# A change to a kernel

A Trainium2 kernel in Tile for eight cores. Each change is traced through the code before it is run; then its result is given, and at the end why.

## The inputs

From the reference program:

~~~python
kernel_name = 'mk_prb_d1_jaxref_r8_f12407'
~~~

The reference program's inputs, by name, type and shape, before any split over the cores:

~~~text
L0_attn_x: bfloat16 [16, 256, 128]
L0_attn_a_log: bfloat16 [128, 16]
L0_attn_b: bfloat16 [128, 16]
L0_attn_c: bfloat16 [128, 16]
L0_attn_dt_w: bfloat16 [128, 128]
L0_attn_dt_b: bfloat16 [128]
L0_attn_conv_w: bfloat16 [128, 1, 3]
L0_attn_conv_b: bfloat16 [128]
L0_ffn_ln_g: bfloat16 [128]
L0_ffn_ln_b: bfloat16 [128]
L0_ffn_Wq: bfloat16 [128, 1024]
L0_ffn_Wk: bfloat16 [128, 1024]
L0_ffn_Wv: bfloat16 [128, 1024]
L0_ffn_q_scale: bfloat16 [16, 1, 64]
L0_ffn_k_scale: bfloat16 [16, 1, 64]
L0_ffn_Wo: bfloat16 [1024, 128]
L0_ffn_gate_w: bfloat16 [128, 8]
L0_ffn_gate_b: bfloat16 [8]
L0_ffn_w1: bfloat16 [8, 128, 512]
L0_ffn_b1: bfloat16 [8, 512]
L0_ffn_w2: bfloat16 [8, 512, 128]
L0_ffn_b2: bfloat16 [8, 128]
~~~

## The kernel

This version passes the check below.

~~~python
import concourse.bass as bass
import concourse.tile as tile
from concourse import mybir
F32 = mybir.dt.float32
BF16 = mybir.dt.bfloat16
ACT = mybir.ActivationFunctionType
ALU = mybir.AluOpType
AX = mybir.AxisListType
NB = 4
HP = 8
NE = 8
FK = 4
DS = 16
LIMIT = 60.0
def input_shard_spec():
    return {"L0_attn_x": (("core_a", "core_b", "hbm"), None, None)}
def kernel(tc, ins, outs):
    nc = tc.nc
    out = outs[0]
    x = ins["L0_attn_x"]
    P = 128
    with (
        tc.sbuf_pool(name="const", bufs=1) as cp,
        tc.sbuf_pool(name="work", bufs=2) as wp,
        tc.psum_pool(name="psS", bufs=2) as psS,
        tc.psum_pool(name="psM", bufs=2) as psM,
        tc.psum_pool(name="psX", bufs=1) as psX,
        tc.psum_pool(name="psY", bufs=1) as psY,
    ):
        def ct(name, shape, dt=BF16):
            return cp.tile(shape, dt, name=name)
        def pm(name, shape, dt=F32):
            return psM.tile(shape, dt, name=name, tag="mm")
        def px(name, shape, dt=F32):
            return psX.tile(shape, dt, name=name, tag="x")
        def after(later, *earlier):
            for e in earlier:
                tc.add_manual_dep(later.ins, e.ins.name, mybir.DependencyInfo(
                    mybir.DependencyClass.NoSync, mybir.DependencyReason.DATA), reason="order on one engine")
        nc.scalar.preload_act_table_set("natural_log_exp_and_others")
        x_sb = ct("x_sb", [P, NB, P])
        nc.sync.dma_start(out=x_sb[:], in_=x.rearrange("b (h p) d -> p (b h) d", p=P))
        wq = ct("wq", [P, 1024])
        wk = ct("wk", [P, 1024])
        wv = ct("wv", [P, 1024])
        cols = ct("cols", [P, 4])
        nc.scalar.dma_start(out=cols[:, 0:1], in_=ins["L0_ffn_ln_g"][:].unsqueeze(1))
        nc.sync.dma_start(out=cols[:, 1:2], in_=ins["L0_ffn_ln_b"][:].unsqueeze(1))
        nc.scalar.dma_start(out=wq[:], in_=ins["L0_ffn_Wq"][:, :])
        nc.scalar.dma_start(out=wk[:], in_=ins["L0_ffn_Wk"][:, :])
        cw = ct("cw", [P, 3])
        nc.sync.dma_start(out=cw[:], in_=ins["L0_attn_conv_w"].rearrange("c o k -> c (o k)"))
        dtw = ct("dtw", [P, P])
        nc.sync.dma_start(out=dtw[:], in_=ins["L0_attn_dt_w"][:, :])
        nc.sync.dma_start(out=cols[:, 3:4], in_=ins["L0_attn_conv_b"][:].unsqueeze(1))
        nc.sync.dma_start(out=cols[:, 2:3], in_=ins["L0_attn_dt_b"][:].unsqueeze(1))
        nc.sync.dma_start(out=wv[:], in_=ins["L0_ffn_Wv"][:, :])
        abc = ct("abc", [P, 3, DS])
        for i, n in enumerate(["L0_attn_a_log", "L0_attn_b", "L0_attn_c"]):
            nc.sync.dma_start(out=abc[:, i, :], in_=ins[n][:, :])
        qk8 = ct("qk8", [HP, 2, P])
        nc.sync.dma_start(out=qk8[:, 0, :], in_=ins["L0_ffn_q_scale"].rearrange("(k h) o d -> k (h o d)", h=2))
        nc.sync.dma_start(out=qk8[:, 1, :], in_=ins["L0_ffn_k_scale"].rearrange("(k h) o d -> k (h o d)", h=2))
        ident = ct("ident", [P, P])
        nc.gpsimd.memset(ident[:], 0.0)
        nc.gpsimd.affine_select(out=ident[:], in_=ident[:], compare_op=ALU.not_equal, fill=1.0, base=0,
                                pattern=[[-1, P]], channel_multiplier=1)
        wz = ct("wz", [P, 512])
        nc.vector.memset(wz[:], 0.0)
        wps = px("wps", [P, 512])
        for i in range(11):
            nc.tensor.matmul(out=wps[:], lhsT=wz[:, 0:P], rhs=wz[:], start=True, stop=True)
        eps = ct("eps", [P, 3], F32)
        nc.vector.memset(eps[:, 0:1], 1e-5)
        nc.vector.memset(eps[:, 1:2], 1e-10)
        nc.vector.memset(eps[:, 2:3], 1e-12)
        xnT = ct("xnT", [P, 2, 258])
        nc.gpsimd.memset(xnT[:, :, 0:258:257], 0.0)
        blk = ct("blk", [P, 64])
        nc.gpsimd.memset(blk[:], 0.0)
        for half in range(2):
            nc.gpsimd.memset(blk[64 * half:64 * half + 64, 32 + half:33 + half], 1.0)
        def stats(src, mv, js, tag):
            for j in js:
                st = wp.tile([P, 6], F32, name="st" + tag, bufs=4)
                nc.vector.bn_stats(out=st[:], in_=src[:, j, :])
                nc.vector.bn_aggr(out=mv[:, j, :], in_=st[:])
        def rsqrt(dst, src, scale, bias):
            return (nc.scalar.activation(out=dst, in_=src, func=ACT.Ln, scale=scale, bias=bias),
                    nc.scalar.activation(out=dst, in_=dst, func=ACT.Exp, scale=-0.5))
        mv = ct("mv", [P, NB, 2], F32)
        stats(x_sb, mv, range(NB), "a")
        r2 = ct("r2", [P, NB], F32)
        r2_done = rsqrt(r2[:], mv[:, :, 1], 1.0 + 1e-5, eps[:, 1:2])[1]
        r1 = ct("r1", [P, NB], F32)
        after(rsqrt(r1[:], mv[:, :, 1], 1.0, eps[:, 0:1])[0], r2_done)
        gbf = ct("gbf", [P, 4], F32)
        nc.scalar.copy(out=gbf[:, 0:2], in_=cols[:, 0:2])
        hn = ct("hn", [P, NB, P])
        xn = ct("xn", [P, NB, P])
        hT = ct("hT", [P, NB * P])
        tp = pm("tp", [P, NB, P], BF16)
        for j in range(NB):
            nc.vector.tensor_scalar(out=hn[:, j, :], in0=x_sb[:, j, :], scalar1=mv[:, j, 0:1], scalar2=r2[:, j:j + 1],
                                    op0=ALU.subtract, op1=ALU.mult)
            tr = nc.tensor.transpose(tp[:, j, :], hn[:, j, :], ident[:])
        for j in range(4):
            after(nc.tensor.matmul(out=wps[:], lhsT=wz[:, 0:P], rhs=wz[:], start=True, stop=True), tr)
        rbc = ct("rbc", [P, HP, 2, 512])
        GR = ((0, 1, 2, 3), (4, 5, 6, 7))
        raw = ct("raw", [P, HP, 2, 512])
        va = ct("va", [P, NB, 16, 65])
        pqs, sqs, sss, pvs = {}, {}, {}, {}
        last_rbc = [None]
        def project(hp):
            pq = pqs[hp] = psS.tile([P, 2, 512], F32, name="S", tag="S")
            for qk, w in enumerate((wq, wk)):
                nc.tensor.matmul(out=pq[:, qk, :], lhsT=w[:, hp * P:(hp + 1) * P], rhs=hT[:], start=True, stop=True)
        def keep(hp):
            if hp == 5:
                nc.vector.tensor_copy(out=raw[:, hp], in_=pqs[hp][:])
            else:
                nc.scalar.copy(out=raw[:, hp], in_=pqs[hp][:])
        def square(hp):
            sq = sqs[hp] = wp.tile([P, 2, 512], BF16, name="sq", bufs=4)
            if hp == 4:
                for qk in range(2):
                    nc.gpsimd.tensor_tensor(out=sq[:, qk, :], in0=raw[:, hp, qk, :], in1=raw[:, hp, qk, :], op=ALU.mult)
            else:
                nc.vector.tensor_tensor(out=sq[:], in0=raw[:, hp], in1=raw[:, hp], op=ALU.mult)
        def sums(g, hps):
            if g not in sss:
                sss[g] = px("ss", [P, 512])
            for hp in hps:
                for qk in range(2):
                    c = 32 * (2 * (hp % 2) + qk)
                    m = 32 - 2 * (hp // 2)
                    nc.tensor.matmul(out=sss[g][c:c + 32, :], lhsT=blk[:, m:m + 32], rhs=sqs[hp][:, qk, :],
                                     start=(hp < GR[g][0] + 2), stop=(hp >= GR[g][-1] - 1), tile_position=(0, c))
        def norms(g):
            rl = wp.tile([P, 512], F32, name="rl")
            rn = wp.tile([P, 512], BF16, name="rn")
            nc.scalar.activation(out=rl[:], in_=sss[g][:], func=ACT.Ln, bias=eps[:, 2:3])
            nc.scalar.activation(out=rn[:], in_=rl[:], func=ACT.Exp, scale=-0.5)
            for hp in GR[g]:
                for qk in range(2):
                    r0 = 32 * (2 * (hp % 2) + qk) + 2 * (hp // 2)
                    last_rbc[0] = nc.sync.dma_start(out=rbc[:, hp, qk, :], in_=rn[r0:r0 + 2, :].unsqueeze(1).broadcast_to([2, 64, 512]))
        def values(k):
            pv = pvs[k] = psS.tile([P, 2, 512], F32, name="S", tag="S")
            for half in range(2):
                nc.tensor.matmul(out=pv[:, half, :], lhsT=hT[:, k * P:(k + 1) * P],
                                 rhs=wv[:, half * 512:(half + 1) * 512], start=True, stop=True)
        def keep_values(k):
            src = pvs[k][:].rearrange("p a (h d) -> p (a h) d", d=64)
            if k % 2:
                nc.scalar.copy(out=va[:, k, :, 0:64], in_=src)
            else:
                nc.vector.tensor_copy(out=va[:, k, :, 0:64], in_=src)
        qT = raw[:, :, 0, :]
        kT = raw[:, :, 1, :]
        def normed(hp):
            nc.vector.scalar_tensor_tensor(out=qT[:, hp, :], in0=qT[:, hp, :], scalar=ccol[:, hp:hp + 1],
                                           in1=rbc[:, hp, 0, :], op0=ALU.mult, op1=ALU.mult)
            nc.vector.tensor_tensor(out=kT[:, hp, :], in0=kT[:, hp, :], in1=rbc[:, hp, 1, :], op=ALU.mult)
        c8 = ct("c8", [HP, P])
        ccol = ct("ccol", [P, HP], F32)
        cwf = ct("cwf", [P, 3], F32)
        dcw = ct("dcw", [P, 3, P])
        xf = ct("xf", [P, 512])
        dwT = ct("dwT", [P, P])
        dt_ = ct("dt_", [P, 512], F32)
        u = ct("u", [P, 512], F32)
        sp = ct("sp", [P, DS], F32)
        spm = ct("spm", [P, DS], F32)
        wbc = ct("wbc", [P, DS], F32)
        dg = ct("dg", [P, DS, P])
        def dgs(a, b):
            for d in range(a, b):
                nc.gpsimd.tensor_scalar(out=dg[:, d, :], in0=ident[:], scalar1=wbc[:, d:d + 1], scalar2=None, op0=ALU.mult)
        ET = mybir.EngineType
        with tc.manual_schedule(engines={ET.PE, ET.Activation, ET.DVE, ET.Pool}):
            nc.vector.tensor_scalar(out=hT[:], in0=tp[:].rearrange("p k c -> p (k c)"), scalar1=gbf[:, 0:1], scalar2=gbf[:, 1:2],
                                    op0=ALU.mult, op1=ALU.add)
            nc.gpsimd.tensor_copy(out=gbf[:, 2:4], in_=cols[:, 2:4])
            nc.gpsimd.tensor_copy(out=cwf[:], in_=cw[:])
            nc.gpsimd.memset(va[:, :, :, 64:65], 1.0)
            nc.gpsimd.tensor_tensor(out=wbc[:], in0=abc[:, 1, :], in1=abc[:, 2, :], op=ALU.mult)
            project(0)
            project(1)
            tp2 = pm("tp2", [P, NB, P], BF16)
            for j in range(NB):
                nc.vector.tensor_scalar(out=xn[:, j, :], in0=x_sb[:, j, :], scalar1=mv[:, j, 0:1], scalar2=r1[:, j:j + 1],
                                        op0=ALU.subtract, op1=ALU.mult)
                nc.tensor.transpose(tp2[:, j, :], xn[:, j, :], ident[:])
            keep(0)
            nc.vector.scalar_tensor_tensor(out=c8[:], in0=qk8[:, 0, :], scalar=10.0, in1=qk8[:, 1, :], op0=ALU.mult, op1=ALU.mult)
            for k in range(3):
                nc.vector.tensor_scalar(out=dcw[:, k, :], in0=ident[:], scalar1=cwf[:, k:k + 1], scalar2=None, op0=ALU.mult)
            cps = pm("cps", [P, HP], BF16)
            nc.tensor.transpose(cps[:], c8[:], ident[0:HP, 0:HP])
            square(0)
            keep(1)
            project(2)
            nc.vector.tensor_copy(out=xnT[:, :, 1:257], in_=tp2[:].rearrange("p (b n) c -> p b (n c)", b=2))
            dwp = pm("dwp", [P, P], BF16)
            nc.tensor.transpose(dwp[:], dtw[:], ident[:])
            square(1)
            keep(2)
            project(3)
            xc = pm("xc", [P, 2, 256])
            for k in range(3):
                nc.tensor.matmul(out=xc[:], lhsT=dcw[:, k, :], rhs=xnT[:, :, k:k + 256], start=(k == 0), stop=(k == 2))
            sums(0, (0, 1))
            nc.vector.tensor_copy(out=ccol[:], in_=cps[:])
            nc.vector.tensor_copy(out=dwT[:], in_=dwp[:])
            nc.vector.scalar_tensor_tensor(out=sp[:], in0=abc[:, 0, :], scalar=-1.0, in1=abc[:, 0, :], op0=ALU.mult, op1=ALU.min)
            square(2)
            keep(3)
            project(4)
            nc.scalar.activation(out=xf[:], in_=xc[:].rearrange("p b t -> p (b t)"), func=ACT.Identity, bias=gbf[:, 3:4])
            square(3)
            sums(0, (2, 3))
            zp = pm("zp", [P, 512])
            nc.tensor.matmul(out=zp[:], lhsT=dwT[:], rhs=xf[:], start=True, stop=True)
            nc.vector.tensor_scalar(out=dt_[:], in0=zp[:], scalar1=gbf[:, 2:3], scalar2=-40.0, op0=ALU.add, op1=ALU.max)
            project(5)
            keep(4)
            norms(0)
            keep(5)
            dgs(0, 9)
            square(4)
            project(6)
            values(0)
            square(5)
            keep(6)
            project(7)
            square(6)
            nc.scalar.activation(out=dt_[:], in_=dt_[:], func=ACT.Exp, scale=-1.0)
            keep_values(0)
            keep(7)
            sums(1, (4, 5))
            nc.scalar.activation(out=dt_[:], in_=dt_[:], func=ACT.Ln, bias=1.0)
            square(7)
            values(1)
            sums(1, (6, 7))
            normed(0)
            nc.scalar.activation(out=dt_[:], in_=dt_[:], func=ACT.Exp, scale=-1.0)
            dgs(9, 13)
            nc.vector.tensor_scalar(out=dt_[:], in0=dt_[:], scalar1=0.1 - 0.001, scalar2=0.001, op0=ALU.mult, op1=ALU.add)
            nc.scalar.activation(out=sp[:], in_=sp[:], func=ACT.Exp)
            nc.scalar.activation(out=sp[:], in_=sp[:], func=ACT.Ln, bias=1.0)
            norms(1)
            nc.gpsimd.tensor_tensor(out=u[:], in0=dt_[:], in1=xf[:], op=ALU.mult)
            nc.gpsimd.memset(dt_[:].rearrange("p (b t) -> p b t", b=2)[:, :, 0:1], 1e34)
            nc.gpsimd.tensor_scalar(out=spm[:], in0=abc[:, 0, :], scalar1=0.0, scalar2=None, op0=ALU.max)
            nc.gpsimd.tensor_tensor(out=sp[:], in0=sp[:], in1=spm[:], op=ALU.add)
            nc.gpsimd.tensor_scalar(out=sp[:], in0=sp[:], scalar1=1e-30, scalar2=-1.0, op0=ALU.max, op1=ALU.mult)
            dgs(13, 16)
            values(2)
            keep_values(1)
            keep_values(2)
            values(3)
            keep_values(3)
        def late(*a, **k):
            after(nc.sync.dma_start(*a, **k), last_rbc[0])
        x_pj = ct("x_pj", [P, NB, P])
        late(out=x_pj[:], in_=x.rearrange("b (q j) d -> (b q) j d", j=NB))
        lnb_bc = ct("lnb_bc", [P, P])
        late(out=lnb_bc[:], in_=ins["L0_ffn_ln_b"][:].unsqueeze(0).broadcast_to([P, P]))
        wo = ct("wo", [P, HP, P])
        late(out=wo[:], in_=ins["L0_ffn_Wo"].rearrange("(k p) d -> p k d", p=P))
        gw = ct("gw", [P, NE])
        late(out=gw[:], in_=ins["L0_ffn_gate_w"][:, :])
        gb = ct("gb", [P, NE])
        late(out=gb[:], in_=ins["L0_ffn_gate_b"][:].unsqueeze(0).broadcast_to([P, NE]))
        b1t = ct("b1t", [NE, 512])
        late(out=b1t[:], in_=ins["L0_ffn_b1"][:, :])
        b2t = ct("b2t", [NE, P])
        late(out=b2t[:], in_=ins["L0_ffn_b2"][:, :])
        w1 = ct("w1", [P, NE, 512])
        w2 = ct("w2", [P, NE, FK, P])
        for e in range(0, NE, 4):
            late(out=w1[:, e:e + 4, :], in_=ins["L0_ffn_w1"][e:e + 4].rearrange("e d f -> d e f"))
            late(out=w2[:, e:e + 4], in_=ins["L0_ffn_w2"][e:e + 4].rearrange("e (p k) d -> p e k d", k=FK))
        lng_bc = ct("lng_bc", [P, P])
        late(out=lng_bc[:], in_=ins["L0_ffn_ln_g"][:].unsqueeze(0).broadcast_to([P, P]))
        o_sb = ct("o_sb", [P, NB, 1024])
        oT = ct("oT", [P, HP, 512])
        dA = ct("dA", [P, DS, 512], F32)
        def logits(u):
            hp, b = divmod(u, 2)
            S = Ss[u] = psS.tile([P, 2, 512], F32, name="S", tag="S")
            t0 = b * 256
            for c, k, w in ((0, 0, 256), (256, 128, 128)):
                for h in range(2):
                    s = slice(64 * h, 64 * h + 64)
                    nc.tensor.matmul(out=S[:, h, c:c + w], lhsT=kT[s, hp, t0 + k:t0 + k + 128],
                                     rhs=qT[s, hp, t0 + k:t0 + k + w], start=True, stop=True)
        def probs(u):
            pT = pTs[u] = wp.tile([P, 2, 384], BF16, name="pT", bufs=6)
            nc.scalar.activation(out=pT[:], in_=Ss.pop(u)[:, :, 0:384], func=ACT.Exp)
        def causal(u):
            v = pTs[u][:].rearrange("p h (n c) -> p h n c", c=128)[:, :, 0:3:2, :]
            nc.gpsimd.affine_select(out=v, in_=v, compare_op=ALU.is_ge, fill=0.0, base=0,
                                    pattern=[[0, 2], [0, 2], [1, 128]], channel_multiplier=-1)
        def heads_out(u):
            hp, b = divmod(u, 2)
            pT = pTs.pop(u)
            av = avs[u] = pm("av", [P, 2, 2, 65])
            for h in range(2):
                hh = 2 * hp + h
                nc.tensor.matmul(out=av[:, 0, h, :], lhsT=pT[:, h, 0:128], rhs=va[:, 2 * b, hh, :], start=True, stop=True)
                nc.tensor.matmul(out=av[:, 1, h, :], lhsT=pT[:, h, 128:256], rhs=va[:, 2 * b, hh, :], start=True, stop=False)
                nc.tensor.matmul(out=av[:, 1, h, :], lhsT=pT[:, h, 256:384], rhs=va[:, 2 * b + 1, hh, :], start=False, stop=True)
        def heads_norm(u):
            hp, b = divmod(u, 2)
            av = avs.pop(u)
            rc = wp.tile([P, 2, 2, 1], F32, name="rc", bufs=3)
            nc.vector.reciprocal(out=rc[:], in_=av[:, :, :, 64:65])
            ov = o_sb[:, 2 * b:2 * b + 2, hp * P:(hp + 1) * P].rearrange("p n (h d) -> p n h d", h=2)
            nc.vector.tensor_tensor(out=ov, in0=av[:, :, :, 0:64], in1=rc[:].broadcast_to([P, 2, 2, 64]), op=ALU.mult)
        def flip(hp):
            to = tos[hp] = pm("to", [P, 4, P], BF16)
            for k in range(NB):
                nc.tensor.transpose(to[:, k, :], o_sb[:, k, hp * P:(hp + 1) * P], ident[:])
        def keep_flip(hp):
            nc.vector.tensor_copy(out=oT[:, hp, :], in_=tos.pop(hp)[:].rearrange("p k c -> p (k c)"))
        Ss, pTs, avs, tos, s_ds = {}, {}, {}, {}, {}
        wop = px("wop", [P, NB, P])
        yacc = psY.tile([P, NB, P], F32, name="yacc", tag="y")
        def wo_acc(hp):
            for j in range(NB):
                nc.tensor.matmul(out=wop[:, j, :], lhsT=oT[:, hp, j:512:NB], rhs=wo[:, hp, :],
                                 start=(hp == 0 and j == 0), stop=(hp == HP - 1), skip_group_check=True)
        def decay(d):
            nc.scalar.activation(out=dA[:, d, :], in_=dt_[:], func=ACT.Exp, scale=sp[:, d:d + 1])
        def scan(d):
            s_ds[d] = wp.tile([P, 512], BF16, name="s_d", bufs=8)
            return nc.vector.tensor_tensor_scan(out=s_ds[d][:], data0=dA[:, d, :], data1=u[:], initial=0.0,
                                                op0=ALU.mult, op1=ALU.add)
        def collect(d):
            for j in range(NB):
                nc.tensor.matmul(out=yacc[:, j, :], lhsT=s_ds[d][:, j:512:NB], rhs=dg[:, d, :], start=False,
                                 stop=(d == DS - 1), skip_group_check=True)
        def warm(n):
            wps = psS.tile([P, 2, 512], F32, name="S", tag="S")
            for _ in range(n):
                nc.tensor.matmul(out=wps[:, 0, :], lhsT=wz[:, 0:P], rhs=wz[:], start=True, stop=True)
        b1c = ct("b1c", [P, FK, NE], F32)
        mv2 = ct("mv2", [P, NB, 2], F32)
        r3 = ct("r3", [P, NB], F32)
        mr = ct("mr", [P, NB, 1], F32)
        h2n = [ct(f"h2n{j}", [P, P]) for j in range(NB)]
        h2T = ct("h2T", [P, 512])
        NU = 2 * HP
        NORMED = {0: 4, 2: 5, 5: 6, 8: 7}
        SCANS = {3: 0, 7: 1, 11: 2, 15: 3, 17: 4}
        DECAYS = {1: (2,), 3: (3,), 5: (4,), 7: (5,), 9: (6,), 11: (7,), 13: (8,), 15: (9, 10, 11, 12, 13, 14, 15)}
        with tc.manual_schedule(engines={ET.PE, ET.Activation, ET.DVE, ET.Pool}):
            decay(0)
            logits(0)
            decay(1)
            for hp in (1, 2, 3):
                normed(hp)
            for s in range(NU + 4):
                if s + 1 < NU:
                    logits(s + 1)
                if s < NU:
                    probs(s)
                    causal(s)
                for d in DECAYS.get(s, ()):
                    decay(d)
                if 0 <= s - 2 < NU:
                    heads_out(s - 2)
                    heads_norm(s - 2)
                if s % 2 == 0 and s >= 4:
                    flip((s - 4) // 2)
                    keep_flip((s - 4) // 2)
                if s % 2 and s >= 5:
                    wo_acc((s - 5) // 2)
                if s in NORMED:
                    normed(NORMED[s])
                if s == 6:
                    nc.tensor.matmul(out=yacc[:].rearrange("p k c -> p (k c)"), lhsT=ident[:],
                                     rhs=x_pj[:].rearrange("p k c -> p (k c)"), start=True, stop=False, skip_group_check=True)
                    nc.tensor.matmul(out=yacc[:], lhsT=ident[:], rhs=lnb_bc[:].unsqueeze(1).broadcast_to([P, NB, P]),
                                     start=False, stop=False, skip_group_check=True)
                if s - 2 in SCANS and s >= 9:
                    collect(SCANS[s - 2])
                if s == 8:
                    collect(SCANS[3])
                if s in SCANS:
                    scan(SCANS[s])
                if s == NU + 2:
                    b1ps = pm("b1ps", [P, FK, NE], BF16)
                    for f in range(FK):
                        nc.tensor.transpose(b1ps[:, f, :], b1t[:, f:512:FK], ident[0:NE, 0:NE])
                    nc.vector.tensor_copy(out=b1c[:], in_=b1ps[:])
            warm(9)
            for j in range(NB):
                st = wp.tile([P, 6], F32, name="stb", bufs=4)
                nc.vector.bn_stats(out=st[:], in_=wop[:, j, :])
                nc.vector.bn_aggr(out=mv2[:, j, :], in_=st[:])
            rsqrt(r3[:], mv2[:, :, 1], 1.0, eps[:, 0:1])
            nc.vector.scalar_tensor_tensor(out=mr[:], in0=mv2[:, :, 0:1], scalar=-1.0, in1=r3[:].unsqueeze(2), op0=ALU.mult, op1=ALU.mult)
            tp3 = pm("tp3", [P, NB, P], BF16)
            for j in (0, 2, 1, 3):
                if j < 2:
                    nc.vector.tensor_scalar(out=h2n[j][:], in0=wop[:, j, :], scalar1=mv2[:, j, 0:1], scalar2=r3[:, j:j + 1],
                                            op0=ALU.subtract, op1=ALU.mult)
                else:
                    nc.scalar.activation(out=h2n[j][:], in_=wop[:, j, :], func=ACT.Identity, scale=r3[:, j:j + 1], bias=mr[:, j, :])
                nc.tensor.transpose(tp3[:, j, :], h2n[j][:], ident[:])
            table = nc.scalar.preload_act_table_set("gelu_apprx_tanh_and_others")
            warm(3)
            nc.vector.tensor_scalar(out=h2T[:], in0=tp3[:].rearrange("p k c -> p (k c)"), scalar1=gbf[:, 0:1], scalar2=gbf[:, 1:2],
                                    op0=ALU.mult, op1=ALU.add)
        with tc.manual_schedule(engines={mybir.EngineType.PE}):
            banks = [psS.tile([P, 2, 512], F32, name="S", tag="S") for _ in range(2)]
            bank = [banks[i // 2][:, i % 2, :] for i in range(4)]
            hid, po, mos, gelus = {}, {}, {}, []
            def up(i):
                nc.tensor.matmul(out=bank[i % 4], lhsT=w1[:, i // FK, i % FK:512:FK], rhs=h2T[:], start=True, stop=True)
            def gelu(i):
                e, f = divmod(i, FK)
                if f == 0:
                    hid[e] = wp.tile([P, FK, 512], BF16, name="hid")
                gelus.append(nc.scalar.activation(out=hid[e][:, f, :], in_=bank[i % 4], func=ACT.Gelu_apprx_tanh, bias=b1c[:, f, e:e + 1]))
                after(gelus[-1], table)
            def down(i):
                e, f = divmod(i, FK)
                if f == 0:
                    po[e] = pm("po", [P, NB, P])
                for j in range(NB):
                    nc.tensor.matmul(out=po[e][:, j, :], lhsT=hid[e][:, f, j * P:(j + 1) * P], rhs=w2[:, e, f, :],
                                     start=(f == 0 and j == 0), stop=(f == FK - 1), skip_group_check=True)
            up(0)
            up(1)
            gp = px("gp", [P, NB, NE])
            for j in range(NB):
                nc.tensor.matmul(out=gp[:, j, :], lhsT=h2T[:, j * P:(j + 1) * P], rhs=gw[:], start=True, stop=True)
            up(2)
            gm = ct("gm", [P, NB, 1], F32)
            gs = ct("gs", [P, NB, NE], F32)
            nc.vector.tensor_tensor(out=gs[:], in0=gp[:], in1=gb[:].unsqueeze(1).broadcast_to([P, NB, NE]), op=ALU.add)
            nc.vector.tensor_reduce(out=gm[:], in_=gs[:], axis=AX.X, op=ALU.max)
            nc.vector.tensor_tensor(out=gs[:], in0=gs[:], in1=gm[:].broadcast_to([P, NB, NE]), op=ALU.subtract)
            gexp = nc.scalar.activation(out=gs[:], in_=gs[:], func=ACT.Tanh, scale=0.5)
            after(gexp, table)
            gden = ct("gden", [P, NB, NE], F32)
            nc.vector.tensor_scalar(out=gden[:], in0=gs[:], scalar1=-1.0, scalar2=1.0, op0=ALU.mult, op1=ALU.add)
            nc.vector.reciprocal(out=gden[:], in_=gden[:])
            nc.vector.scalar_tensor_tensor(out=gs[:], in0=gs[:], scalar=1.0, in1=gden[:], op0=ALU.add, op1=ALU.mult)
            nc.vector.tensor_reduce(out=gm[:], in_=gs[:], axis=AX.X, op=ALU.add)
            nc.vector.reciprocal(out=gm[:], in_=gm[:])
            nc.vector.tensor_tensor(out=gs[:], in0=gs[:], in1=gm[:].broadcast_to([P, NB, NE]), op=ALU.mult)
            gsb = ct("gsb", [P, NB, NE])
            gate_done = nc.vector.tensor_copy(out=gsb[:], in_=gs[:])
            cm = ct("cm", [HP, 1])
            nc.vector.tensor_reduce(out=cm[:], in_=c8[:], axis=AX.X, op=ALU.max, apply_absolute_value=True)
            cmx = ct("cmx", [1, 1], F32)
            flag = ct("flag", [1, 1], mybir.dt.int32)
            acc = [ct(f"acc{i}", [P, NB, P], F32) for i in range(2)]
            fin = ct("fin", [P, NB, P], F32)
            late_scans = list(range(len(SCANS), DS))
            when = {min(NE * FK - 1, int(6 + 2.5 * n)): d for n, d in enumerate(late_scans)}
            for i in range(NE * FK + 1):
                if i < NE * FK:
                    gelu(i)
                if i + 3 < NE * FK:
                    up(i + 3)
                if i >= 1:
                    down(i - 1)
                    e, f = divmod(i - 1, FK)
                    if f == FK - 1:
                        if e == NE - 1:
                            for j in range(NB):
                                nc.vector.scalar_tensor_tensor(out=fin[:, j, :], in0=po[e][:, j, :], scalar=gs[:, j, e:e + 1],
                                                               in1=acc[(e - 1) % 2][:, j, :], op0=ALU.mult, op1=ALU.add)
                        elif e == NE - 2:
                            for j in range(NB):
                                nc.vector.scalar_tensor_tensor(out=acc[e % 2][:, j, :], in0=po[e][:, j, :], scalar=gs[:, j, e:e + 1],
                                                               in1=acc[(e - 1) % 2][:, j, :], op0=ALU.mult, op1=ALU.add)
                        elif e == 0:
                            mo = wp.tile([P, NB, P], F32, name="mo", bufs=3)
                            nc.vector.tensor_tensor(out=mo[:], in0=po[e][:], in1=gs[:, :, e:e + 1].broadcast_to([P, NB, P]), op=ALU.mult)
                            mo0 = mo
                        else:
                            mo = wp.tile([P, NB, P], F32, name="mo", bufs=3)
                            nc.vector.tensor_tensor(out=mo[:], in0=po[e][:], in1=gs[:, :, e:e + 1].broadcast_to([P, NB, P]), op=ALU.mult)
                            nc.gpsimd.tensor_tensor(out=acc[e % 2][:], in0=mo0[:] if e == 1 else acc[(e - 1) % 2][:], in1=mo[:], op=ALU.add)
                if i == 8:
                    gtp = px("gtp", [NE, NB, P], BF16)
                    for j in range(NB):
                        nc.tensor.transpose(gtp[:, j, :], gsb[:, j, :], ident[:])
                    gsT = ct("gsT", [NE, NB, P])
                    nc.vector.tensor_copy(out=gsT[:], in_=gtp[:])
                if i == 10:
                    b2s = px("b2s", [P, NB, P])
                    for j in range(NB):
                        nc.tensor.matmul(out=b2s[:, j, :], lhsT=gsT[:, j, :], rhs=b2t[:], start=True, stop=True)
                    nc.vector.tensor_tensor(out=acc[1][:], in0=b2s[:], in1=acc[1][:], op=ALU.add)
                if i == 16:
                    cmp_ = px("cmp_", [1, HP], BF16)
                    nc.tensor.transpose(cmp_[:], cm[:], ident[0:HP, 0:HP])
                    nc.vector.tensor_reduce(out=cmx[:], in_=cmp_[:], axis=AX.X, op=ALU.max)
                    nc.vector.tensor_scalar(out=flag[:], in0=cmx[:], scalar1=LIMIT, scalar2=None, op0=ALU.is_gt)
                if i in (1, 4, 6, 9, 11, 14, 16, 18, 21, 23, 25) and late_scans:
                    after(scan(late_scans.pop(0)), gate_done)
                if i in when:
                    collect(when[i])
        table = nc.scalar.preload_act_table_set("abs_reciprocal_sqrt_and_small")
        after(table, *gelus)
        mv3 = ct("mv3", [P, NB, 2], F32)
        r4 = ct("r4", [P, NB], F32)
        res = [ct(f"res{i}", [P, 2 * P]) for i in range(2)]
        every = [ct(f"every{i}", [P, 8, 2 * P]) for i in range(2)]
        def last_sum(table):
            for i in range(2):
                js = (2 * i, 2 * i + 1)
                stats(fin, mv3, js, "c")
                ars = nc.scalar.activation(out=r4[:, js[0]:js[1] + 1], in_=mv3[:, js[0]:js[1] + 1, 1], func=ACT.Abs_reciprocal_sqrt, bias=eps[:, 0:1])
                if table is not None:
                    after(ars, table)
                for j in js:
                    nc.vector.scalar_tensor_tensor(out=fin[:, j, :], in0=fin[:, j, :], scalar=mv3[:, j, 0:1], in1=lng_bc[:],
                                                   op0=ALU.subtract, op1=ALU.mult)
                for j in js:
                    nc.vector.scalar_tensor_tensor(out=res[i][:, (j % 2) * P:(j % 2) * P + P], in0=fin[:, j, :], scalar=r4[:, j:j + 1],
                                                   in1=yacc[:, j, :], op0=ALU.mult, op1=ALU.add)
        last_sum(table)
        ov = out.rearrange("(r b) (q j) d -> (b q) r j d", r=8, j=NB)
        def gather():
            with tc.collective(replica_groups=[list(range(8))], shared_outs=[e[:] for e in every], sems=2) as cc:
                for i in range(2):
                    cc.remote_dma_broadcast_einops(every[i][:], res[i][:], remote_sem=cc.sems[i], repeat="R p f -> S p R f")
                for i in range(2):
                    cc.wait_inc(cc.sems[i], 16, acquire=[every[i][:]])
            for i in range(2):
                for h in range(2):
                    nc.sync.dma_start(out=ov[:, 4 * h:4 * h + 4, 2 * i:2 * i + 2, :],
                                      in_=every[i][:].rearrange("p r (j d) -> p r j d", j=2)[:, 4 * h:4 * h + 4])
        gather()
        def again():
            for hp in range(HP):
                for b in range(2):
                    t0 = b * 256
                    S = psS.tile([P, 2, 512], F32, name="S", tag="S")
                    for h in range(2):
                        s = slice(64 * h, 64 * h + 64)
                        for n in range(2):
                            w = 128 * (n + 1)
                            nc.tensor.matmul(out=S[:, h, 256 * n:256 * n + w], lhsT=qT[s, hp, t0 + 128 * n:t0 + 128 * n + 128],
                                             rhs=kT[s, hp, t0:t0 + w], start=True, stop=True)
                    lg = dA[:, 2 * b:2 * b + 2, :].rearrange("p h (n c) -> p (h n) c", n=2)
                    pr = rbc[:, b, :, :].rearrange("p h (n c) -> p (h n) c", n=2)
                    for h in range(2):
                        nc.vector.tensor_copy(out=lg[:, 2 * h, 0:128], in_=S[:, h, 0:128])
                        nc.vector.memset(lg[:, 2 * h, 128:256], -1e9)
                        nc.vector.tensor_copy(out=lg[:, 2 * h + 1, :], in_=S[:, h, 256:512])
                        for n in range(2):
                            v = lg[:, 2 * h + n, 128 * n:128 * n + 128]
                            nc.gpsimd.affine_select(out=v, in_=v, compare_op=ALU.is_ge, fill=-1e9, base=0,
                                                    pattern=[[-1, 128]], channel_multiplier=1)
                    rm = wp.tile([P, 4, 1], F32, name="rm")
                    nc.vector.tensor_reduce(out=rm[:], in_=lg, axis=AX.X, op=ALU.max)
                    nc.vector.tensor_tensor(out=lg, in0=lg, in1=rm[:].broadcast_to([P, 4, 256]), op=ALU.subtract)
                    nc.scalar.activation(out=lg, in_=lg, func=ACT.Exp)
                    nc.vector.tensor_reduce(out=rm[:], in_=lg, axis=AX.X, op=ALU.add)
                    nc.vector.reciprocal(out=rm[:], in_=rm[:])
                    nc.vector.tensor_tensor(out=pr, in0=lg, in1=rm[:].broadcast_to([P, 4, 256]), op=ALU.mult)
                    pt = pm("pt", [P, 2, 3, P], BF16)
                    for h in range(2):
                        for c, (n, k) in enumerate(((0, 0), (1, 0), (1, 1))):
                            nc.tensor.transpose(pt[:, h, c, :], pr[:, 2 * h + n, 128 * k:128 * k + 128], ident[:])
                    ps = rbc[:, 2 + b, :, 0:384].rearrange("p h (c t) -> p h c t", c=3)
                    nc.vector.tensor_copy(out=ps, in_=pt[:])
                    av = pm("av", [P, 2, 2, 64])
                    for h in range(2):
                        hh = 2 * hp + h
                        nc.tensor.matmul(out=av[:, 0, h, :], lhsT=ps[:, h, 0, :], rhs=va[:, 2 * b, hh, 0:64], start=True, stop=True)
                        nc.tensor.matmul(out=av[:, 1, h, :], lhsT=ps[:, h, 1, :], rhs=va[:, 2 * b, hh, 0:64], start=True, stop=False)
                        nc.tensor.matmul(out=av[:, 1, h, :], lhsT=ps[:, h, 2, :], rhs=va[:, 2 * b + 1, hh, 0:64], start=False, stop=True)
                    nc.vector.tensor_copy(out=o_sb[:, 2 * b:2 * b + 2, hp * P:(hp + 1) * P],
                                          in_=av[:].rearrange("p n h d -> p n (h d)"))
                flip(hp)
                keep_flip(hp)
            wo2 = pm("wo2", [P, NB, P])
            for hp in range(HP):
                for j in range(NB):
                    nc.tensor.matmul(out=wo2[:, j, :], lhsT=oT[:, hp, j:512:NB], rhs=wo[:, hp, :],
                                     start=(hp == 0 and j == 0), stop=(hp == HP - 1), skip_group_check=True)
            stats(wo2, mv2, range(NB), "d")
            rsqrt(r3[:], mv2[:, :, 1], 1.0, eps[:, 0:1])
            tp4 = pm("tp4", [P, NB, P], BF16)
            for j in range(NB):
                nc.vector.tensor_scalar(out=h2n[j][:], in0=wo2[:, j, :], scalar1=mv2[:, j, 0:1], scalar2=r3[:, j:j + 1],
                                        op0=ALU.subtract, op1=ALU.mult)
                nc.tensor.transpose(tp4[:, j, :], h2n[j][:], ident[:])
            nc.vector.tensor_scalar(out=h2T[:], in0=tp4[:].rearrange("p k c -> p (k c)"), scalar1=gbf[:, 0:1], scalar2=gbf[:, 1:2],
                                    op0=ALU.mult, op1=ALU.add)
            g2 = pm("g2", [P, NB, NE])
            for j in range(NB):
                nc.tensor.matmul(out=g2[:, j, :], lhsT=h2T[:, j * P:(j + 1) * P], rhs=gw[:], start=True, stop=True)
            nc.vector.tensor_tensor(out=gs[:], in0=g2[:], in1=gb[:].unsqueeze(1).broadcast_to([P, NB, NE]), op=ALU.add)
            nc.vector.tensor_reduce(out=gm[:], in_=gs[:], axis=AX.X, op=ALU.max)
            nc.vector.tensor_tensor(out=gs[:], in0=gs[:], in1=gm[:].broadcast_to([P, NB, NE]), op=ALU.subtract)
            nc.scalar.activation(out=gs[:], in_=gs[:], func=ACT.Exp)
            nc.vector.tensor_reduce(out=gm[:], in_=gs[:], axis=AX.X, op=ALU.add)
            nc.vector.reciprocal(out=gm[:], in_=gm[:])
            nc.vector.tensor_tensor(out=gs[:], in0=gs[:], in1=gm[:].broadcast_to([P, NB, NE]), op=ALU.mult)
            nc.vector.tensor_copy(out=gsb[:], in_=gs[:])
            gt2 = pm("gt2", [NE, NB, P], BF16)
            for j in range(NB):
                nc.tensor.transpose(gt2[:, j, :], gsb[:, j, :], ident[:])
            nc.vector.tensor_copy(out=gsT[:], in_=gt2[:])
            b2p = pm("b2p", [P, NB, P])
            for j in range(NB):
                nc.tensor.matmul(out=b2p[:, j, :], lhsT=gsT[:, j, :], rhs=b2t[:], start=True, stop=True)
            nc.vector.tensor_copy(out=fin[:], in_=b2p[:])
            for e in range(NE):
                hd = wp.tile([P, FK, 512], BF16, name="hid")
                for f in range(FK):
                    up2 = psS.tile([P, 2, 512], F32, name="S", tag="S")
                    nc.tensor.matmul(out=up2[:, 0, :], lhsT=w1[:, e, f:512:FK], rhs=h2T[:], start=True, stop=True)
                    nc.scalar.activation(out=hd[:, f, :], in_=up2[:, 0, :], func=ACT.Gelu_apprx_tanh, bias=b1c[:, f, e:e + 1])
                dn = pm("dn", [P, NB, P])
                for f in range(FK):
                    for j in range(NB):
                        nc.tensor.matmul(out=dn[:, j, :], lhsT=hd[:, f, j * P:(j + 1) * P], rhs=w2[:, e, f, :],
                                         start=(f == 0 and j == 0), stop=(f == FK - 1), skip_group_check=True)
                for j in range(NB):
                    nc.vector.scalar_tensor_tensor(out=fin[:, j, :], in0=dn[:, j, :], scalar=gs[:, j, e:e + 1],
                                                   in1=fin[:, j, :], op0=ALU.mult, op1=ALU.add)
            last_sum(None)
            gather()
        unsafe = nc.values_load(flag[0:1, 0:1], min_val=0, max_val=1, skip_runtime_bounds_check_because="a comparison gives 0 or 1")
        with tc.If(unsafe > 0):
            again()
~~~

## The check

Each version is built for the chip and then run in the instruction-level simulator with its race detector on. The run must end, and the outputs must be finite and agree with the reference within bounds. A version can fail by a data race, a semaphore race, a deadlock, NaN or inf, wrong values, a read of memory that it has not written, or a refusal by the build. The simulator fills memory that was never written with NaN and refuses most reads of bytes that still belong to an earlier tile. Tile gives a tile its slot at its first write; tiles of one tag take their slots in the order in which the code first writes them, while other ready work may be reordered; a deadlock over slots is found when the kernel is built.

## Change 1, to the kernel above

~~~diff
--- before.py
+++ after.py
@@ -159,10 +159,11 @@
                 nc.vector.tensor_copy(out=va[:, k, :, 0:64], in_=src)
         qT = raw[:, :, 0, :]
         kT = raw[:, :, 1, :]
-        def normed(hp):
+        def normed(hp, k=True):
             nc.vector.scalar_tensor_tensor(out=qT[:, hp, :], in0=qT[:, hp, :], scalar=ccol[:, hp:hp + 1],
                                            in1=rbc[:, hp, 0, :], op0=ALU.mult, op1=ALU.mult)
-            nc.vector.tensor_tensor(out=kT[:, hp, :], in0=kT[:, hp, :], in1=rbc[:, hp, 1, :], op=ALU.mult)
+            if k:
+                nc.vector.tensor_tensor(out=kT[:, hp, :], in0=kT[:, hp, :], in1=rbc[:, hp, 1, :], op=ALU.mult)
         c8 = ct("c8", [HP, P])
         ccol = ct("ccol", [P, HP], F32)
         cwf = ct("cwf", [P, 3], F32)
@@ -228,7 +229,7 @@
             keep(4)
             norms(0)
             keep(5)
-            dgs(0, 9)
+            dgs(0, 6)
             square(4)
             project(6)
             values(0)
@@ -246,7 +247,6 @@
             sums(1, (6, 7))
             normed(0)
             nc.scalar.activation(out=dt_[:], in_=dt_[:], func=ACT.Exp, scale=-1.0)
-            dgs(9, 13)
             nc.vector.tensor_scalar(out=dt_[:], in0=dt_[:], scalar1=0.1 - 0.001, scalar2=0.001, op0=ALU.mult, op1=ALU.add)
             nc.scalar.activation(out=sp[:], in_=sp[:], func=ACT.Exp)
             nc.scalar.activation(out=sp[:], in_=sp[:], func=ACT.Ln, bias=1.0)
@@ -256,7 +256,6 @@
             nc.gpsimd.tensor_scalar(out=spm[:], in0=abc[:, 0, :], scalar1=0.0, scalar2=None, op0=ALU.max)
             nc.gpsimd.tensor_tensor(out=sp[:], in0=sp[:], in1=spm[:], op=ALU.add)
             nc.gpsimd.tensor_scalar(out=sp[:], in0=sp[:], scalar1=1e-30, scalar2=-1.0, op0=ALU.max, op1=ALU.mult)
-            dgs(13, 16)
             values(2)
             keep_values(1)
             keep_values(2)
@@ -313,22 +312,23 @@
                 nc.tensor.matmul(out=av[:, 0, h, :], lhsT=pT[:, h, 0:128], rhs=va[:, 2 * b, hh, :], start=True, stop=True)
                 nc.tensor.matmul(out=av[:, 1, h, :], lhsT=pT[:, h, 128:256], rhs=va[:, 2 * b, hh, :], start=True, stop=False)
                 nc.tensor.matmul(out=av[:, 1, h, :], lhsT=pT[:, h, 256:384], rhs=va[:, 2 * b + 1, hh, :], start=False, stop=True)
-        def heads_norm(u):
+        def heads_den(u):
+            rc = wp.tile([P, 2, 2, 1], F32, name="rc", bufs=3)
+            nc.vector.reciprocal(out=rc[:], in_=avs[u][:, :, :, 64:65])
+            return rc
+        def heads_norm(u, rc):
             hp, b = divmod(u, 2)
             av = avs.pop(u)
-            rc = wp.tile([P, 2, 2, 1], F32, name="rc", bufs=3)
-            nc.vector.reciprocal(out=rc[:], in_=av[:, :, :, 64:65])
             ov = o_sb[:, 2 * b:2 * b + 2, hp * P:(hp + 1) * P].rearrange("p n (h d) -> p n h d", h=2)
             nc.vector.tensor_tensor(out=ov, in0=av[:, :, :, 0:64], in1=rc[:].broadcast_to([P, 2, 2, 64]), op=ALU.mult)
-        def flip(hp):
-            to = tos[hp] = pm("to", [P, 4, P], BF16)
+        def flip(hp, alone=False):
+            to = tos[hp] = pm("to2", [P, 4, P], BF16) if alone else psY.tile([P, 4, P], BF16, name="to", tag="y")
             for k in range(NB):
                 nc.tensor.transpose(to[:, k, :], o_sb[:, k, hp * P:(hp + 1) * P], ident[:])
         def keep_flip(hp):
             nc.vector.tensor_copy(out=oT[:, hp, :], in_=tos.pop(hp)[:].rearrange("p k c -> p (k c)"))
         Ss, pTs, avs, tos, s_ds = {}, {}, {}, {}, {}
         wop = px("wop", [P, NB, P])
-        yacc = psY.tile([P, NB, P], F32, name="yacc", tag="y")
         def wo_acc(hp):
             for j in range(NB):
                 nc.tensor.matmul(out=wop[:, j, :], lhsT=oT[:, hp, j:512:NB], rhs=wo[:, hp, :],
@@ -354,7 +354,9 @@
         h2n = [ct(f"h2n{j}", [P, P]) for j in range(NB)]
         h2T = ct("h2T", [P, 512])
         NU = 2 * HP
-        NORMED = {0: 4, 2: 5, 5: 6, 8: 7}
+        NORMED = {0: 4, 2: 5, 4: 6, 6: 7}
+        WO = {7: 0, 9: 1, 11: 2, 13: 3, 15: 4, 17: 5, 18: 6, 19: 7}
+        KNORM = {0: 5, 2: 6, 4: 7}
         SCANS = {3: 0, 7: 1, 11: 2, 15: 3, 17: 4}
         DECAYS = {1: (2,), 3: (3,), 5: (4,), 7: (5,), 9: (6,), 11: (7,), 13: (8,), 15: (9, 10, 11, 12, 13, 14, 15)}
         with tc.manual_schedule(engines={ET.PE, ET.Activation, ET.DVE, ET.Pool}):
@@ -368,28 +370,25 @@
                     logits(s + 1)
                 if s < NU:
                     probs(s)
+                    if s in KNORM:
+                        hp = KNORM[s]
+                        nc.gpsimd.tensor_tensor(out=kT[:, hp, :], in0=kT[:, hp, :], in1=rbc[:, hp, 1, :], op=ALU.mult)
                     causal(s)
                 for d in DECAYS.get(s, ()):
                     decay(d)
                 if 0 <= s - 2 < NU:
                     heads_out(s - 2)
-                    heads_norm(s - 2)
+                    rc = heads_den(s - 2)
                 if s % 2 == 0 and s >= 4:
                     flip((s - 4) // 2)
+                if s in NORMED:
+                    normed(NORMED[s], NORMED[s] not in KNORM.values())
+                if 0 <= s - 2 < NU:
+                    heads_norm(s - 2, rc)
+                if s % 2 == 0 and s >= 4:
                     keep_flip((s - 4) // 2)
-                if s % 2 and s >= 5:
-                    wo_acc((s - 5) // 2)
-                if s in NORMED:
-                    normed(NORMED[s])
-                if s == 6:
-                    nc.tensor.matmul(out=yacc[:].rearrange("p k c -> p (k c)"), lhsT=ident[:],
-                                     rhs=x_pj[:].rearrange("p k c -> p (k c)"), start=True, stop=False, skip_group_check=True)
-                    nc.tensor.matmul(out=yacc[:], lhsT=ident[:], rhs=lnb_bc[:].unsqueeze(1).broadcast_to([P, NB, P]),
-                                     start=False, stop=False, skip_group_check=True)
-                if s - 2 in SCANS and s >= 9:
-                    collect(SCANS[s - 2])
-                if s == 8:
-                    collect(SCANS[3])
+                if s in WO:
+                    wo_acc(WO[s])
                 if s in SCANS:
                     scan(SCANS[s])
                 if s == NU + 2:
@@ -397,7 +396,15 @@
                     for f in range(FK):
                         nc.tensor.transpose(b1ps[:, f, :], b1t[:, f:512:FK], ident[0:NE, 0:NE])
                     nc.vector.tensor_copy(out=b1c[:], in_=b1ps[:])
-            warm(9)
+            yacc = psY.tile([P, NB, P], F32, name="yacc", tag="y")
+            nc.tensor.matmul(out=yacc[:].rearrange("p k c -> p (k c)"), lhsT=ident[:],
+                             rhs=x_pj[:].rearrange("p k c -> p (k c)"), start=True, stop=False, skip_group_check=True)
+            nc.tensor.matmul(out=yacc[:], lhsT=ident[:], rhs=lnb_bc[:].unsqueeze(1).broadcast_to([P, NB, P]),
+                             start=False, stop=False, skip_group_check=True)
+            for d in sorted(SCANS.values()):
+                collect(d)
+            dgs(6, DS)
+            warm(2)
             for j in range(NB):
                 st = wp.tile([P, 6], F32, name="stb", bufs=4)
                 nc.vector.bn_stats(out=st[:], in_=wop[:, j, :])
@@ -584,7 +591,7 @@
                         nc.tensor.matmul(out=av[:, 1, h, :], lhsT=ps[:, h, 2, :], rhs=va[:, 2 * b + 1, hh, 0:64], start=False, stop=True)
                     nc.vector.tensor_copy(out=o_sb[:, 2 * b:2 * b + 2, hp * P:(hp + 1) * P],
                                           in_=av[:].rearrange("p n h d -> p n (h d)"))
-                flip(hp)
+                flip(hp, alone=True)
                 keep_flip(hp)
             wo2 = pm("wo2", [P, NB, P])
             for hp in range(HP):
~~~

### Trace

1. The diff in order.
 - `normed` gains `k=True`, which can skip the `kT` multiply (buffer `raw`).
 - `dgs(0, 9)` becomes `dgs(0, 6)`; `dgs(9, 13)` and `dgs(13, 16)` go (buffer `dg`, Pool).
 - `heads_norm` splits into `heads_den` (tile `rc`, 3 slots) and `heads_norm(u, rc)`.
 - `flip` takes its tile from psY tag "y" (1 slot), or from psM tag "mm" when `alone`.
 - `yacc` (tag "y") moves to after the loop.
 - `NORMED` changes; `WO` and `KNORM` are new.
 - In the loop, Pool gets the `kT` multiplies for 5, 6 and 7, DVE work is reordered, `wo_acc` follows `WO`, and the collects leave.
 - After the loop come the `yacc` seeds, five collects, `dgs(6, DS)` and `warm(2)`.
 - `again` calls `flip(hp, alone=True)`.

2. Is every q and k half normalised once before its logits? `normed(0)` stays in the first block, and 1 to 3 come before the loop. `NORMED` gives 4 at s=0, 5 at s=2, 6 at s=4 and 7 at s=6. The argument `NORMED[s] not in KNORM.values()` is True for 4, so DVE does its k; it is False for 5, 6 and 7, whose k Pool does at s=0, 2 and 4. First readers: `logits(8)` (hp 4) is issued at s=7, `logits(10)` at s=9, `logits(12)` at s=11 and `logits(14)` at s=13. Each comes after its writers in the code, so a tracked RAW dependency exists. No half is done twice.

3. Is the new Pool operation legal and safe? `nc.gpsimd.tensor_tensor(out=kT[:, hp, :], in0=kT[:, hp, :], in1=rbc[:, hp, 1, :], op=ALU.mult)` uses three bf16 SBUF operands of [128, 512]. The Trainium skill's PSUM page bars GpSimd from PSUM, and nothing here lies there. For hp 5, `raw` is written by `keep(5)` on DVE and read by `square(5)` on DVE; both precede in program order, so Tile emits cross-engine waits. The DVE `normed(5, False)` at s=2 writes the q half, which is disjoint. In-place use keeps the same access pattern, and each core works on its own partitions.

4. Can that Pool operation stall into a cycle? At s=0 it stands in front of `causal(0)` and waits for the `rbc` DMA of hp 5. That DMA comes from `norms(1)`, an ACT pair in the first block fed by `sums(1, ...)`. Pool's share of that chain is `square(4)`, issued earlier on Pool. Nothing in the chain needs `causal(0)`, so this can cost time only.

5. Tag "y" with one slot: who holds it? `flip(0)` writes at s=4 and `keep_flip(0)` on DVE reads at s=4; `flip(1)` writes at s=6; and so on to `flip(7)` at s=18. For a middle trip, s=10: PE runs `logits(11)`, `heads_out(8)`, then `flip(3)`. `flip(3)` needs the slot back from `keep_flip(2)` (DVE, s=8) and `o_sb` columns 384:512 from `heads_norm(6)` at s=8 and `heads_norm(7)` at s=9. DVE at s=10 runs the reciprocal for unit 8, `heads_norm(8)`, `keep_flip(3)`. All of PE's needs lie at earlier positions of DVE, and DVE's needs at earlier PE positions. No loop forms.

6. Does moving `heads_norm(s-2)` after `flip` lose data? At s=4, `flip(0)` reads units 0 and 1, written at s=2 and s=3; `heads_norm(2)` writes columns of hp 1. At s=18, `flip(7)` needs units 14 and 15, normalised at s=16 and s=17. The condition `s - 2 < NU` is false at s=18, so the last normalisation is unit 15 at s=17, in time.

7. `rc` and `av`. `heads_den` reads `avs[u]` without popping; `heads_norm` pops it in the same trip and receives that trip's `rc`. Trips 0 and 1 skip both under the same condition. Tag "mm" (2 slots) now carries only `av` in the loop: `heads_out(u)` waits for `heads_norm(u-2)`, two trips earlier. At s=18 `b1ps` needs the slot of unit 14, freed at s=16.

8. `WO` against `keep_flip`: wo 0 at 7 (flip at 4), 1 at 9 (6), 2 at 11 (8), 3 at 13 (10), 4 at 15 (12), 5 at 17 (14), 6 at 18 (16), 7 at 19 (18). All eight occur, in ascending order, so `start=(hp == 0 and j == 0)` is still first in the `wop` bank and clears it. `bn_stats` on `wop` come after the loop.

9. `yacc`. Its first write is the `x_pj` matmul with `start=True` over 512 fp32 columns. The slot is free after `keep_flip(7)`, which nothing later on PE blocks. The Trainium skill's PSUM page says a first matmul with the flag clears the written-bits of the bank over the written quadrants and then sets them, so residue of the `to` transposes cannot be added. The `lnb_bc` matmul and the collects accumulate with `start=False`. The closure `collect` names `yacc`, and its first call follows the assignment.

10. Collects and `s_d`: `sorted(SCANS.values())` is 0 to 4, scanned at s=3, 7, 11, 15 and 17. Five of eight slots are held to the loop's end. Scans 5, 6 and 7 take the other three at i=1, 4 and 6; scan 8 at i=9 reuses slot 0, freed by `collect(0)`. Each of 0 to 15 is collected once, since `when` covers 5 to 15.

11. Is `dg` written before each collect? `dgs(0, 6)` writes 0 to 5 in the first block, which serves collects 0 to 4 and `collect(5)` at i=6. `dgs(6, DS)` writes 6 to 15 on Pool in the second block; the first reader is `collect(6)` at i=8. `wbc` and `ident` are never overwritten, and Pool's inputs for these have long been ready.

12. `again`: `pm("to2", ...)` uses tag "mm", with `pt` and `av` released in turn; `wo2` comes after the last `keep_flip`. Taking tag "y" there would have fought `yacc`, still read by `last_sum(None)`; `alone=True` avoids that. PSUM banks: psS 4, psM 2, psX 1, psY 1, still 8. No SBUF tile grows.

13. `warm(2)` instead of `warm(9)` writes a scratch "S" tile nobody reads; only clock warmth changes.

14. Weighing: no fault was found. The riskiest new access is `yacc` taking the single "y" slot after eight `to` tiles; `keep_flip(7)` at s=18 frees it and `start=True` resets the bits. The forecast is that the version passes.

Verdict before the run: it passes the check (chance of passing: 93 in 100).

### Result

The version passed the check.

## Why change 1 passed

A near version deadlocked:

~~~text
concourse.bass_interp.DeadlockException: Deadlock detected!
Tile to_1387 (needed by I-1388, InstMatmult from kernel.py::327) is waiting for a slot of tag 'y' of pool 'psY' (bufs=1); all of that tag's slots are held by yacc_832.
If the tiles on a line above must be live at the same time, raise bufs= for their tag or give some of them another tag.
Core 0, ins I-1389, InstMatmult from kernel.py::327 deadlocked waiting for instruction I-1388, InstMatmult from kernel.py::327 to start in instruction I-1389
Core 0, ins I-1390, InstMatmult from kernel.py::327 deadlocked waiting for instruction I-1388, InstMatmult from kernel.py::327 to start in instruction I-1390
[cut]
~~~

From that version to this one:

~~~diff
--- before.py
+++ after.py
@@ -322,6 +322,6 @@
             ov = o_sb[:, 2 * b:2 * b + 2, hp * P:(hp + 1) * P].rearrange("p n (h d) -> p n h d", h=2)
             nc.vector.tensor_tensor(out=ov, in0=av[:, :, :, 0:64], in1=rc[:].broadcast_to([P, 2, 2, 64]), op=ALU.mult)
-        def flip(hp):
-            to = tos[hp] = psY.tile([P, 4, P], BF16, name="to", tag="y")
+        def flip(hp, alone=False):
+            to = tos[hp] = pm("to2", [P, 4, P], BF16) if alone else psY.tile([P, 4, P], BF16, name="to", tag="y")
             for k in range(NB):
                 nc.tensor.transpose(to[:, k, :], o_sb[:, k, hp * P:(hp + 1) * P], ident[:])
@@ -356,4 +356,5 @@
         NU = 2 * HP
         NORMED = {0: 4, 2: 5, 4: 6, 6: 7}
+        WO = {7: 0, 9: 1, 11: 2, 13: 3, 15: 4, 17: 5, 18: 6, 19: 7}
         KNORM = {0: 5, 2: 6, 4: 7}
         SCANS = {3: 0, 7: 1, 11: 2, 15: 3, 17: 4}
@@ -376,9 +377,9 @@
                 for d in DECAYS.get(s, ()):
                     decay(d)
-                if s % 2 == 0 and s >= 4:
-                    flip((s - 4) // 2)
                 if 0 <= s - 2 < NU:
                     heads_out(s - 2)
                     rc = heads_den(s - 2)
+                if s % 2 == 0 and s >= 4:
+                    flip((s - 4) // 2)
                 if s in NORMED:
                     normed(NORMED[s], NORMED[s] not in KNORM.values())
@@ -387,6 +388,6 @@
                 if s % 2 == 0 and s >= 4:
                     keep_flip((s - 4) // 2)
-                if s % 2 and s >= 5:
-                    wo_acc((s - 5) // 2)
+                if s in WO:
+                    wo_acc(WO[s])
                 if s in SCANS:
                     scan(SCANS[s])
@@ -591,5 +592,5 @@
                     nc.vector.tensor_copy(out=o_sb[:, 2 * b:2 * b + 2, hp * P:(hp + 1) * P],
                                           in_=av[:].rearrange("p n h d -> p n (h d)"))
-                flip(hp)
+                flip(hp, alone=True)
                 keep_flip(hp)
             wo2 = pm("wo2", [P, NB, P])
~~~

The easiest place to break is the single psY slot of tag "y", now shared by the `to` tiles and `yacc`. Inside the loop the order is sound: `yacc` is first written after the loop, when `keep_flip(7)` at s=18 has read the last `to`.

The danger lies in the arm `with tc.If(unsafe > 0): again()`. There `yacc` is still live, because `last_sum(None)` at the end of `again` reads `in1=yacc[:, j, :]`. Any `flip` before that read which asks for tag "y" can never get the slot.

The near version did so: its `flip(hp)` in `again` took `psY.tile(..., tag="y")`. The message says `to_1387` waits for tag 'y' (bufs=1), "held by yacc_832". The message does not name `again`, but this `to` must be one of its tiles: tiles of one tag are first written in code order, the loop's `to` tiles all come before `yacc`, and the only `flip` calls after `yacc` are in `again`.

The deciding rule is in the code and the message: one slot, and a holder whose last read comes after the waiter and depends on it. `flip(hp, alone=True)` closes it by taking `pm("to2", ...)` from the two "mm" slots, where `pt` and `av` are each read out in turn. The version before the change used "mm" in `flip` everywhere, which protected it. The near version got no program, so nothing reached a chip.

The trace in hindsight. The forecast was right. Step 12 decided it: it names the fight for "y" with `yacc`, "still read by `last_sum(None)`", which is what the near version's message shows. Step 14 ranked the loop's hand-over to `yacc` as riskiest; that is sound (steps 5 and 9), but the slot conflict that a run shows is the one in `again`.

Step 7 is false in "carries only `av` in the loop": `b1ps` also takes "mm" at s=18, inside the loop, as the same step goes on to say.

The pass settles the doubts of steps 4 and 5 about cycles between engines, for the simulator.

To carry over. When two kinds of tile are made to share a tag with one slot, check at every call of the shared helper, including calls in a conditional arm, that no read of the tile that holds the slot by then comes after the call and depends on it.
